# A change to a kernel

A Trainium2 kernel in raw Bass. Each change is traced through the code before it is run; then its result is given, and at the end why.

## The inputs

The reference program's inputs, by name, type and shape:

~~~text
x: float32 [8, 256, 1024]
ctx_4096: float32 [8, 256, 1024]
L0_attn_w_qkv: float32 [1024, 1536]
L0_attn_w_o: float32 [1024, 1024]
L0_xattn_Wq: float32 [1024, 1024]
L0_xattn_bq: float32 [1024]
L0_xattn_Wk: float32 [1024, 1024]
L0_xattn_bk: float32 [1024]
L0_ffn_qweight: int32 [8, 1024, 32]
L0_ffn_lut4: float32 [1024, 16]
L0_ffn_lut8: float32 [1024, 256]
L0_ffn_bias: float32 [1024]
~~~

## The kernel

This version passes the check below. Parts that the changes do not touch are left out, as marked.

~~~python
import itertools
import math
from contextlib import ExitStack
import numpy as np
import concourse.bass as bass
from concourse import mybir
F32, F32R, I32 = mybir.dt.float32, mybir.dt.float32r, mybir.dt.int32
ALU, ACT, AX = mybir.AluOpType, mybir.ActivationFunctionType, mybir.AxisListType
P = 128
BATCH, SEQ, D = 8, 256, 1024
TOK = BATCH * SEQ
TILES = TOK // P
KT = D // P
HEADS, KVH, HD = 32, 8, 32
# ... lines 15 to 28 left out
GROUPS = TOK // GROUP
FULL = GROUPS - 1
# ... lines 31 to 44 left out
def decoder_layer(nc, x, x_cols, ctx_in, ctx_cols, w_qkv, w_o, wq, bq, wk, bk, qweight, lut4, bias, rope, out):
# ... lines 46 to 53 left out
    with top:
# ... lines 55 to 112 left out
        def rot_tile(n, t):
            return (rot if n < PAIRS * FULL else rot_last)[:, n % 2, t, :]
# ... lines 115 to 119 left out
        wo_hi, wo_lo, wo_in = parts(a2, "wo", [P, KT, D])
# ... lines 121 to 179 left out
            sem("att_lo_ready"))
        wo_done, wo_pair, y1_part, y1_stats, y1_mv, y1_var, y1_rstd, y1_ready = (
            sem("wo_done"), sem("wo_pair"), sem("y1_part"), sem("y1_stats"), sem("y1_mv"), sem("y1_var"), sem("y1_rstd"), sem("y1_ready"))
        y1_ld, x1_stored = sems("y1_ld", 2), sems("x1_stored", 2)
        wk_ld, b_ld, wk_hi_ready, wk_lo_ready = sems("wk_ld", 2), sem("b_ld"), sem("wk_hi_ready"), sem("wk_lo_ready")
        bhi_ready, blo_ready, b_part_step, bA_done, bA_ready, b_spread, cD_ready = (
            sem("bhi_ready"), sem("blo_ready"), sem("b_part_step"), sem("bA_done"), sem("bA_ready"),
            sem("b_spread"), sem("cD_ready"))
        m_done, m_hi_ready, m_lo_ready, u_done, urow_ready, ubc_ready = (
            sem("m_done"), sem("m_hi_ready"), sem("m_lo_ready"), sem("u_done"), sem("urow_ready"), sem("ubc_ready"))
        ctx_ld, x1_ld = sem("ctx_ld"), sems("x1_ld", GT)
        cx_hi_ready, cx_lo_ready = sem("cx_hi_ready"), sem("cx_lo_ready")
        cT_ld, cT_hi_ready, cT_lo_ready, cT_lo2_ready = (
            sem("cT_ld"), sem("cT_hi_ready"), sem("cT_lo_ready"), sem("cT_lo2_ready"))
        x1ps_ready, x1ps_free, x1T_hi_ready = sem("x1ps_ready"), sem("x1ps_free"), sem("x1T_hi_ready")
        acc_done, acc_free, k_hi_ready = sem("acc_done"), sem("acc_free"), sem("k_hi_ready")
        cu_ready, cu_free, s_ready, d_ready, p2T_hi_ready = (
            sem("cu_ready"), sem("cu_free"), sem("s_ready"), sem("d_ready"), sem("p2T_hi_ready"))
        s2_main, s2_done, nmax2_raw, nmax2_ready, exp2_done, rinv2_ready, p2T_done, p2T_ready = (
            sem("s2_main"), sem("s2_done"), sem("nmax2_raw"), sem("nmax2_ready"), sem("exp2_done"), sem("rinv2_ready"),
            sem("p2T_done"), sem("p2T_ready"))
        y2_stats, y2_mv, y2_var, y2_rstd, y2_ready, x2_stored = (
            sem("y2_stats"), sem("y2_mv"), sem("y2_var"), sem("y2_rstd"), sem("y2_ready"), sems("x2_stored", GT))
        f_ld, bias_ld, x2_ld = sem("f_ld"), sem("bias_ld"), sems("x2_ld", 2)
        x2ps_ready, x2T_hi_ready, x2T_lo_ready, x2b_ready, ffn_done = (
            sem("x2ps_ready"), sem("x2T_hi_ready"), sem("x2T_lo_ready"), sem("x2b_ready"), sem("ffn_done"))
        y3_part, y3_stats, y3_mv, y3_var, y3_rstd, y3_ready, out_stored = (
            sem("y3_part"), sem("y3_stats"), sem("y3_mv"), sem("y3_var"), sem("y3_rstd"), sem("y3_ready"),
            sems("out_stored", 2))
        PAIR_BANK = ((bank[0], bank[1]), (bank[2], bank[3]))
        VBANK = (bank[4], bank[5])
        FBANK = (bank[6], bank[7])
        ORDER = [(g, c) for g in range(FULL) for c in range(PAIRS + 1)]
        PARTS_OF = {(g, c): ((1, 1, 0, 1, 1, 1), (1, 2, 1, 1, 1, 1), (1, 2, 1, 1, 1, 2))[g][c] for g, c in ORDER}
        PART_END = dict(zip(ORDER, itertools.accumulate(PARTS_OF[at] for at in ORDER)))
        DECODED_AT = {b: next(i for i, at in enumerate(ORDER) if PART_END[at] >= 4 * b + 4) for b in range(EARLY)}
        SPREAD_AT = {b: next(i for i, at in enumerate(ORDER) if PART_END[at] >= 4 * b + 1) for b in range(EARLY)}
        F_TURN = {ORDER[i + 2]: b for b, i in DECODED_AT.items() if i + 2 < len(ORDER)}
        LUT_LOAD = {ORDER[i]: b + 1 for b, i in DECODED_AT.items()}
        PLANES_LOAD = {ORDER[i + 1]: b + 1 for b, i in SPREAD_AT.items()}
        SUB = 3 * KVH
        LAG = 3
        PV_LAG = LAG + 2
        OUT_LAG = PV_LAG + 0
        SBANK = (bank[0], bank[1], bank[2])
        TBANK = (bank[3], bank[4])
        OBANK = bank[5]
        WBANK = (bank[6], bank[7])
# ... lines 228 to 243 stand in the diff
            return (0, 1) if pos == 0 else (2, 3) if pos == 1 else (0, 1, 2, 3)
        def probT_used(b, k):
            return 2 * (KVH * b + k // 3) - (2 if k % 3 == 0 else 1)
        def keys_of(pos):
            return 2 * P if pos < 2 else P
        X1PS, ACC, SPS = (bank[2], bank[3]), (bank[4], bank[5]), (bank[6], bank[7])
        def key_use(it):
            return it - 1 if it else ACC_USES - 3
        def att_use(t, half, last):
            return KT - 1 + 2 * t + half + (1 if t == GT - 1 and not last else 0)
        def use_of(g, i):
            return ACC_USES * g + i + 1
        def acc_bank(a, i):
            return ACC[use_of(a, i) % 2]
        X2PS, YPS = (bank[2], bank[3]), ((bank[0], bank[1]), (bank[4], bank[5]))
        block = top.enter_context(nc.Block())
        def wait(eng, s, value):
            if not (isinstance(value, int) and value <= 0):
                eng.wait_ge(s, value)
        def wait_alone(eng, s, value):
            wait(eng, s, value)
            eng.nop(nofuse=True)
        @block.sync
        def _(sp):
            def load_x(g, kt):
                if g:
                    sp.wait_ge(x_used, KT * (g - 1) + kt + 1)
                sp.dma_start(x_in[:, kt, :], x_cols[g * KT + kt, :, :]).then_inc(xw_ld[kt], 16)
            def load_planes(b):
                sp.dma_start(planes[:, :, :], qweight[0:BITS, bass.ds(b * P, P), :].rearrange("q o w -> o q w"))\
                  .then_inc(planes_ld, 16)
            def load_lut(b):
                sp.dma_start(lut[:, :], lut4[bass.ds(b * P, P), :]).then_inc(lut_ld, 16)
            for kt in range(KT):
                sp.dma_start(w_in[:, 0, kt, :], w_qkv[:, 0, kt, :]).then_inc(xw_ld[kt], 16)
                load_x(0, kt)
            for c in range(1, PAIRS + 1):
                sp.dma_start(w_in[:, c, :, :], w_qkv[:, c, :, :]).then_inc(w_ld[c - 1], 16)
                if c == 1:
                    sp.dma_start(tab[:, :, :], rope[:, :, :]).then_inc(tab_ld, 16)
                    load_planes(0)
                    load_lut(0)
            for i, v in enumerate((bq, bk)):
                with nc.allow_non_contiguous_dma(reason="two short vectors, once"):
                    sp.dma_start(b_raw[:, i, :], v.rearrange("(t p) -> p t", p=P)).then_inc(b_ld, 16)
            def store_pair(g, c):
                store_rows(PAIRS * g + c, c, slice(g * GROUP, (g + 1) * GROUP))
            def store_item(i):
                _, c, e = ITEMS[i]
                store_rows(item_pair(i), c, slice(FULL * GROUP + e * SEQ, FULL * GROUP + (e + 1) * SEQ))
# ... lines 294 to 308 left out
            def decode_loads(at):
                if at in F_TURN:
                    store_f(F_TURN[at])
                if at in PLANES_LOAD:
                    sp.wait_ge(codes_ready, 2 * PLANES_LOAD[at])
                    load_planes(PLANES_LOAD[at])
                if at in LUT_LOAD:
                    sp.wait_ge(pick_step, PICKS * LUT_LOAD[at])
                    load_lut(LUT_LOAD[at])
# ... lines 318 to 330 left out
            for g in range(FULL):
# ... lines 332 to 334 left out
                for kt in range(KT):
                    load_x(g + 1, kt)
                decode_loads((g, PAIRS - 2))
                store_pair(g, PAIRS - 2)
                decode_loads((g, PAIRS - 1))
                for j in range(2):
                    store_v(g, j)
                if g < FULL - 1:
                    decode_loads((g, PAIRS))
                store_pair(g, PAIRS - 1)
                if g == 0:
                    sp.wait_ge(r_stored[0], 64 * 3)
                    sp.wait_ge(r_stored[1], 64 * 2)
                    sp.wait_ge(v_stored, 32)
                    for unit in range(3):
                        load_unit(0, unit, False)
            decode_loads((FULL - 1, PAIRS))
            store_v(FULL, 0)
            store_v(FULL, 1)
            def load_wo(kts):
                for kt in kts:
                    sp.dma_start(wo_in[:, kt, :], w_o[kt * P:(kt + 1) * P, :]).then_inc(wo_ld, 16)
            def load_wq(dts):
                for dt in dts:
                    sp.dma_start(wq_in[:, dt, :], wq[dt * P:(dt + 1) * P, :]).then_inc(wq_ld, 16)
            def load_y1(b, st):
                if not isinstance(b, int) or b:
                    sp.wait_ge(x1_stored[st], 16 * b)
                sp.dma_start(y1[:, st, :], xt[bass.ds(b * SEQ + st * P, P), :]).then_inc(y1_ld[st], 16)
            def store_x1(b, st):
                sp.wait_ge(y1_ready, 2 * b + st + 1)
                sp.dma_start(x1_scr[bass.ds(b * SEQ + st * P, P), :], y1[:, st, :]).then_inc(x1_stored[st], 16)
            sp.wait_ge(fps_ready, 2 * EARLY)
            load_unit(0, 3, False)
            store_f(EARLY - 1)
            load_wo((2, 3))
            load_unit(0, 4)
            store_item(2)
            store_item(3)
            load_unit(0, 5)
            store_item(4)
            sp.wait_ge(b_done, item_pair(5) + 1)
            load_wo((4, 5))
            load_unit(0, 6)
            store_item(5)
            load_wo((6, 7))
            store_item(6)
            sp.wait_ge(b_done, item_pair(7) + 1)
# ... lines 383 to 397 stand in the diff
                    load_wq(range(4, KT))
                    for slot in range(2):
                        sp.wait_ge(r_stored[slot], 64 * ((LAST_PAIRS + 1 - slot) // 2))
                    sp.wait_ge(v_stored, 32 * GROUPS)
                    for st in range(2):
                        load_y1(0, st)
                if age >= 2:
                    store_x1(b - 2, 1)
                load_unit(b, 4)
                if age >= 2:
                    load_y1(b - 1, 1)
                for unit in range(5, KVH):
                    load_unit(b, unit)
                store_x1(b - 1, 0)
                if not last:
                    load_unit(b + 1, 0)
                load_y1(b, 0)
                if not last:
                    load_unit(b + 1, 1)
            stage2_batch(1, 1, False)
            with sp.Fori(2, BATCH - 1) as b:
                stage2_batch(b, 2, False)
            stage2_batch(BATCH - 1, 2, True)
            def load_wk(m):
                if m >= 2:
                    sp.wait_ge(u_done, m - 1)
                    sp.wait_ge(m_done, 2 * (m - 1))
                sp.dma_start(wk_in[:, m % 2, :, :], wk[:, m * P:(m + 1) * P].rearrange("(t p) c -> p t c", p=P))\
                  .then_inc(wk_ld[m % 2], 16)
            def load_ctx(g):
                for t in range(GT):
                    sp.dma_start(cx_in[:, t, :], cx[bass.ds(g * GROUP + t * P, P), :]).then_inc(ctx_ld, 16)
            def load_cols(g, dst):
                for kt in range(KT):
                    sp.dma_start(dst[:, kt, :], ctx_cols[bass.ds(g * KT + kt, 1), :, :].rearrange("o p s -> p (o s)"))\
                      .then_inc(cT_ld, 16)
            def load_x1(g, t):
                if not isinstance(g, int) or g:
                    sp.wait_ge(x2_stored[t], 16 * g)
                sp.dma_start(x1_st[:, t, :], x1_scr[bass.ds(g * GROUP + t * P, P), :]).then_inc(x1_ld[t], 16)
            def store_x2(g, t):
                sp.wait_ge(y2_ready, GT * g + t + 1)
                sp.dma_start(x2_scr[bass.ds(g * GROUP + t * P, P), :], x1_st[:, t, :]).then_inc(x2_stored[t], 16)
            sp.wait_ge(pv_done, 2 * KVH * BATCH)
            load_wk(0)
            load_wk(1)
            load_cols(0, cT_first)
            store_x1(BATCH - 2, 1)
# ... lines 446 to 510 left out
        def _(pe):
# ... lines 512 to 516 left out
                for h in range(2):
                    for i in range(4):
                        kt = 4 * h + i
                        mm = nc.tensor.transpose(banks[h][:, i * P:(i + 1) * P], src[:, kt * P:(kt + 1) * P], ident[:, :])
                    mm.then_inc(ready, 1)
            def turn_f(b, banks=FBANK):
                pe.wait_ge(pick_step, PICKS * b + PICKS)
                wait(pe, f_lo_ready, 2 * b)
                turn(decode_tiles(b)[1][:, :].bitcast(F32), banks, fps_ready)
            def qk_pair(g, c):
                n = PAIRS * g + c
                wait(pe, r_ready, n - 1)
                for kt in range(KT):
                    if g == 0 and c == 0:
                        pe.wait_ge(w_lo_ready, kt + 1)
                    if g == 0 and c == 1 and kt % 4 == 0:
                        pe.wait_ge(w_lo_ready, KT + kt // 4 + 1)
                    if g == 0 and c > 1 and kt % 4 == 0:
                        pe.wait_ge(w_lo2_ready, 2 * (c - 2) + kt // 4 + 1)
                    if c == 0:
                        pe.wait_ge(x_lo_ready, KT * g + kt + 1)
                    for half in range(2):
                        cols = slice(half * P, (half + 1) * P)
                        mm = product(PAIR_BANK[n % 2][half][:, :], w_hi[:, c, kt, cols], w_lo[:, c, kt, cols],
                                     x_hi[:, kt, :], x_lo[:, kt, :], kt == 0, kt == KT - 1)
                        if kt == KT - 1:
                            mm.then_inc((a_done, b_done)[half], 1)
            def values(g):
                wait(pe, v_copied, 2 * g)
                for kt in range(KT):
                    if g == 0 and kt % 4 == 0:
                        pe.wait_ge(w_lo2_ready, 2 * (PAIRS - 2) + kt // 4 + 1)
                    for t in range(GT):
                        o = VBANK[t // 2][:, t % 2 * KCOLS:(t % 2 + 1) * KCOLS]
                        toks = slice(t * P, (t + 1) * P)
                        for ps in range(3):
                            mm = nc.tensor.matmul(o, (x_lo if ps == 2 else x_hi)[:, kt, toks],
                                                  (w_lo if ps == 1 else w_hi)[:, PAIRS, kt, :],
                                                  start=kt == 0 and ps == 0 and t % 2 == 0,
                                                  stop=kt == KT - 1 and ps == 2 and t % 2 == 1, skip_group_check=True)
                    mm.then_inc(x_used, 1)
            for at in ORDER:
                if at[1] < PAIRS:
                    qk_pair(*at)
                else:
                    values(at[0])
                if at == (0, 0):
                    pe.wait_ge(consts_step, 4)
# ... lines 565 to 571 stand in the diff
                    o = WBANK[i % 2][:, side * SEQ:(side + 1) * SEQ]
                    if i == 0 and m == 0:
                        pe.wait_ge(f_lo_ready, 2 * (EARLY - 1))
                    if i == 0 and m % 6 == 0:
                        pe.wait_ge(x_lo_ready, KT * FULL + kt + 1)
                    if i in (2, 3) and m == 0:
                        pe.wait_ge(v_copied, 2 * FULL + i - 1)
                    if i > 3 and m == 0:
                        pe.wait_ge(r_ready, item_pair(i - 2) + 1)
                    if what == "values":
                        t = 2 * e + side
                        mm = nc.tensor.matmul(o, (x_lo if ps == 2 else x_hi)[:, kt, t * P:(t + 1) * P],
                                              (w_lo if ps == 1 else w_hi)[:, PAIRS, kt, :], start=m == 0, stop=m == ITEM_MMS - 1,
                                              skip_group_check=True)
                    else:
                        mm = nc.tensor.matmul(o, (w_lo if ps == 2 else w_hi)[:, c, kt, side * P:(side + 1) * P],
                                              (x_lo if ps == 1 else x_hi)[:, kt, e * SEQ:(e + 1) * SEQ], start=m == 0,
                                              stop=m == ITEM_MMS - 1, skip_group_check=True)
                    if m == ITEM_MMS - 1:
                        mm.then_inc(x_used if what == "values" else b_done, 1)
            def turn_last(h):
                pe.wait_ge(pick_step, PICKS * EARLY)
                pe.wait_ge(f_lo_ready, 2 * (EARLY - 1) + h)
                src = decode_tiles(EARLY - 1)[1][:, :].bitcast(F32)
                for i in range(4):
                    mm = nc.tensor.transpose(OBANK[:, i * P:(i + 1) * P], src[:, (4 * h + i) * P:(4 * h + i + 1) * P], ident[:, :])
                mm.then_inc(fps_ready, 1)
            def scores(b, k):
                u, pos, unit = SUB * b + k, k % 3, k // 3
                slot, o = unit % SLOTS, SBANK[pos]
                if pos == 0:
                    pe.wait_ge(unit_ld[slot], 7 * 16 * (KVH // SLOTS * b + unit // SLOTS + 1))
                wait(pe, exp_done, u - 2)
                if isinstance(u, int) and u < 3:
                    pe.wait_ge(r_ready, PAIRS * FULL)
                hs, keys = heads_of(pos), keys_of(pos)
                t0 = P if pos < 2 else 0
                for i, h in enumerate(hs):
                    mm = nc.tensor.matmul(o[:, i * keys:(i + 1) * keys], q3[slot][:, h, t0:t0 + P],
                                     k3[slot][:, 0:keys], start=i == 0, stop=i == len(hs) - 1, skip_group_check=True)
                mm.then_inc(s_done, 1)
            def turn_probs(b, k):
                u, pos = SUB * b + k, k % 3
                pe.wait_ge(prob_ready, u + 1)
                if isinstance(u, int) and u < 2:
                    pe.wait_ge(v_copied, 2 * FULL)
                taken(b, k - 2)
                tb = TBANK[k % 2]
                blocks = [(t, i) for t in range(keys_of(pos) // P) for i in range(len(heads_of(pos)))]
                for at, (t, i) in enumerate(blocks):
                    c = i * keys_of(pos) + t * P
                    mm = nc.tensor.transpose(tb[:, at * P:(at + 1) * P], prob[:, k % 4, c:c + P], ident[:, :])
                mm.then_inc(pT_done, 1)
            def taken(b, k):
                if isinstance(b, int) and SUB * b + k < 0:
# ... lines 627 to 676 left out
            def project_step(b, k, age):
                i = k - WO_STEP
                part = WO[len(WO) * (i % SUB) // SUB:len(WO) * (i % SUB + 1) // SUB]
# ... lines 680 to 683 left out
            def stage2_batch(b, age):
                for k in range(SUB):
                    scores(b, k)
                    if age == 0 and TURN_LAST.get(k) == 0:
# ... lines 688 to 690 left out
                    if age == 0 and TURN_LAST.get(k) == 1:
# ... lines 692 to 697 left out
            def late(b, k, what):
                what(b - 1, k + SUB) if k < 0 else what(b, k)
# ... lines 700 to 885 left out
        def _(act):
# ... lines 887 to 905 left out
            def rope_high(n):
                act.wait_ge(r_ready, n + 1)
                copy(rot_tile(n, 1).bitcast(F32R), rot_tile(n, 0))
                copy(rot_tile(n, 3).bitcast(F32R), rot_tile(n, 2)).then_inc(r_hi_ready, 1)
            def values_out(g, j):
                act.wait_ge(x_used, KT * (g + 1) if g < FULL else KT * FULL + j + 1)
                wait(act, v_stored, 16 * (2 * g + j))
                copy(v_st[:, :, :].rearrange("p t c -> p (t c)"), (VBANK if g < FULL else WBANK)[j][:, :]).then_inc(v_copied, 1)
# ... lines 914 to 919 left out
            for g, c in ORDER:
# ... lines 921 to 923 left out
                if c < PAIRS:
                    rope_high(PAIRS * g + c)
                else:
                    for kt in range(4, KT):
                        x_high(g + 1, kt)
                    values_out(g, 0)
                if g == 0 and c < 3:
                    w_high(c + 3)
                if (g, c) in F_TURN:
                    f_high(F_TURN[g, c])
                if c == PAIRS:
                    values_out(g, 1)
            def exponent(b, k):
                u, pos = SUB * b + k, k % 3
                act.wait_ge(nmax_ready, u + 1)
                wait(act, pT_done, u - 3)
                wait(act, rinv_ready, u - 3)
                keys, n = keys_of(pos), len(heads_of(pos))
                for i in range(n):
                    mm = nc.scalar.activation(prob[:, k % 4, i * keys:(i + 1) * keys], SBANK[pos][:, i * keys:(i + 1) * keys],
                                              ACT.Exp, bias=nmax[:, k % 4, i:i + 1], scale=-1.0,
                                              accum_out=rsum[:, k % 4, i:i + 1])
                mm.then_inc(exp_done, 1)
            def probs_out(b, k):
                u, pos = SUB * b + k, k % 3
                if pos == 1:
                    return
                act.wait_ge(pT_done, u + 1)
                wait(act, pv_done, probT_used(b, k))
                copy(probT[:, k % 4, :], TBANK[k % 2][:, :]).then_inc(pT_act, 1)
            def att_high(b, pair):
                if isinstance(b, int) and b == 0 and pair == 0:
                    for slot in range(2):
                        act.wait_ge(r_stored[slot], 64 * ((PAIRS * FULL + 1 - slot) // 2))
                wait(act, att_ready, KVH * b + 2 * pair + 2)
                if pair < 3:
                    wait(act, wo_pair, 3 * b + pair - 2)
                else:
                    wait(act, wo_done, 4 * b)
                copy(att_hi[:, 2 * pair:2 * pair + 2, :].rearrange("p k s -> p (k s)"),
                     att[:, 2 * pair:2 * pair + 2, :].rearrange("p k s -> p (k s)")).then_inc(att_hi_ready, 1)
            def late(b, k, what):
                what(b - 1, k + SUB) if k < 0 else what(b, k)
            def wq_high(dt, half):
                one = lambda w: w[:, bass.ds(dt, 1), half * BANK:(half + 1) * BANK]
                copy(one(wq_hi), one(wq_in)).then_inc(wq_hi_ready, 1)
            def wo_high(kt):
                act.wait_ge(wo_ld, 16 * KT)
# ... lines 972 to 981 stand in the diff
                        exponent(b, k)
                    else:
                        exponent(b, k)
# ... lines 985 to 992 stand in the diff
                        wo_high(WO_STEPS[age, k])
                    if age and k in WQ_HIGH_STEP:
                        act.wait_ge(wq_ld, 16 * KT)
                        wq_high(b - 1, WQ_HIGH_STEP[k])
            stage2_batch(0, 0)
            stage2_batch(1, 1)
            with act.Fori(2, BATCH) as b:
                stage2_batch(b, 2)
            for k in range(SUB - LAG, SUB):
                probs_out(BATCH - 1, k)
            for pair in (2, 3):
                att_high(BATCH - 1, pair)
            for half in range(2):
                wq_high(KT - 1, half)
            act.wait_ge(b_ld, 32)
            copy(b_hl[:, :, :, 0], b_raw[:, :, :]).then_inc(bhi_ready, 1)
            def wk_high(m, slot, uses):
                act.wait_ge(wk_ld[slot], 16 * uses)
                copy(wk_hi[:, slot, :, :], wk_in[:, slot, :, :]).then_inc(wk_hi_ready, 1)
            def m_high(m, slot, half):
                act.wait_ge(m_done, 2 * m + half + 1)
                copy(m_hi[:, bass.ds(m, 1), half * BANK:(half + 1) * BANK],
                     bank[2 * slot + half][:, :].unsqueeze(1)).then_inc(m_hi_ready, 1)
            def u_row(m):
                act.wait_ge(u_done, m + 1)
                copy(b_rows[0:2, 0, bass.ds(m * P, P)], bank[6][0:2, 0:P]).then_inc(urow_ready, 1)
            wk_high(0, 0, 1)
            wk_high(1, 1, 1)
            act.wait_ge(b_spread, 1)
            copy(cD[:, :], OBANK[:, 0:1]).then_inc(cD_ready, 1)
            for m in range(KT - 1):
                if m == KT - 2:
                    act.wait_ge(fps_ready, 2 * (BATCH - 1))
                for half in range(2):
                    m_high(m, m % 2, half)
                if m == 0:
                    u_row(0)
                if m in F_FOLD:
                    f_high(*F_FOLD[m])
                u_row(m + 1)
                if m < KT - 2:
                    wk_high(m + 2, m % 2, m // 2 + 2)
            act.wait_ge(pick_step, PICKS * BATCH)
            for half in range(2):
                act.wait_ge(b_spread, half + 3)
                copy(u_bc[:, half * BANK:(half + 1) * BANK], WBANK[half][:, :]).then_inc(ubc_ready, 1)
            def ctx_high(g, kt, src):
                if kt == 0:
# ... lines 1041 to 1134 left out
        def _(dve):
# ... lines 1136 to 1151 left out
            def rope_pair(n, c, even, odd):
                ty, seqs = 0 if c == PAIRS - 1 else 2, 2 if n < PAIRS * FULL else 1
                if n < PAIRS * FULL:
# ... lines 1155 to 1157 left out
                if n == PAIRS * FULL:
# ... lines 1159 to 1166 left out
                if n < PAIRS * FULL:
# ... lines 1168 to 1173 left out
            def rope_item(i):
                o = WBANK[i % 2]
                rope_pair(item_pair(i), ITEMS[i][1], o[:, 0:SEQ], o[:, SEQ:2 * SEQ])
            def decode(b):
# ... lines 1178 to 1197 left out
                def leaf(o, i, after=0):
                    at = count[0]
                    count[0] += 1
                    def go():
                        if at == 0:
# ... lines 1203 to 1215 left out
                def choose(o, bit, other):
                    at = count[0]
                    count[0] += 1
                    def go():
                        wait_alone(dve, pick_step, PICKS * b + at)
# ... lines 1221 to 1250 left out
            def maxima(b, k):
                u, pos = SUB * b + k, k % 3
# ... lines 1253 to 1260 left out
            def inverse(b, k):
                u, n = SUB * b + k, len(heads_of(k % 3))
# ... lines 1263 to 1265 left out
            def probs_out(b, k):
                u, pos = SUB * b + k, k % 3
                if pos == 1:
                    dve.wait_ge(pT_done, u + 1)
                    wait(dve, pv_done, probT_used(b, k))
                    nc.vector.tensor_copy(probT[:, k % 4, :], TBANK[k % 2][:, :]).then_inc(pT_dve, 1)
            def out_unit(b, k, behind):
                unit = k // 3
                if k % 3 == 2:
                    dve.wait_ge(pv_done, 2 * (KVH * b + unit + 1))
                    if behind:
                        dve.wait_ge(att_hi_ready, 4 * (b - 1) + unit // 2 + 1)
                    nc.vector.tensor_copy(att[:, unit, :], OBANK[:, 0:SEQ]).then_inc(att_ready, 1)
            def att_low(b, pair):
                dve.wait_ge(att_hi_ready, 4 * b + pair + 1)
                flat = lambda w: w[:, 2 * pair:2 * pair + 2, :].rearrange("p k s -> p (k s)")
                low(flat(att_lo), flat(att), flat(att_hi)).then_inc(att_lo_ready, 1)
            def add_part(b, g):
                st, half = g // 2, g % 2
                cols = slice(half * BANK, (half + 1) * BANK)
                dve.wait_ge(wo_done, 4 * b + g + 1)
                if half == 0:
                    dve.wait_ge(y1_ld[st], 16 * b + 16)
                nc.vector.tensor_tensor(y1[:, st, cols], WBANK[g % 2][:, :], y1[:, st, cols], ALU.add).then_inc(y1_part, 1)
                dve.wait_ge(y1_part, 4 * b + g + 1)
                nc.vector.bn_stats(st1[:, st, half, :], y1[:, st, cols]).then_inc(y1_stats, 1)
                if half == 1:
                    wait_alone(dve, y1_stats, 4 * b + g + 1)
                    nc.vector.bn_aggr(mv1[:, st, :], st1[:, st, :, :].rearrange("p h s -> p (h s)")).then_inc(y1_mv, 1)
                    dve.wait_ge(y1_mv, 2 * b + st + 1)
                    nc.vector.tensor_scalar_add(rs1[:, st, 0:1], mv1[:, st, 1:2], EPS).then_inc(y1_var, 1)
            def normalise(b, st):
                dve.wait_ge(y1_rstd, 2 * b + st + 1)
                nc.vector.tensor_scalar(y1[:, st, :], y1[:, st, :], mv1[:, st, 0:1], rs1[:, st, 1:2], ALU.subtract,
                                        ALU.mult).then_inc(y1_ready, 1)
            def late(b, k, what, *more):
                what(b - 1, k + SUB, *more) if k < 0 else what(b, k, *more)
            def stage2_batch(b, age):
                for k in range(SUB):
                    maxima(b, k)
                    if age or k >= 1:
                        late(b, k - 1, inverse)
                    if k in ADD_STEP and ADD_STEP[k][0] <= age:
                        add_part(b - ADD_STEP[k][0], ADD_STEP[k][1])
                    if age or k >= LAG:
                        late(b, k - LAG, probs_out)
                    if k >= OUT_LAG:
                        out_unit(b, k - OUT_LAG, age > 0)
                    elif age:
# ... lines 1315 to 1324 stand in the diff
                        kt = WO_STEPS[age, k - 1]
                        dve.wait_ge(wo_hi_ready, kt + 1)
                        low(wo_lo[:, kt, :], wo_in[:, kt, :], wo_hi[:, kt, :]).then_inc(wo_lo_ready, 1)
                    if k in NORM_STEP and NORM_STEP[k][0] <= age:
                        normalise(b - NORM_STEP[k][0], NORM_STEP[k][1])
            stage2_batch(0, 0)
            stage2_batch(1, 1)
            with dve.Fori(2, BATCH) as b:
                stage2_batch(b, 2)
            inverse(BATCH - 1, SUB - 1)
            for k in range(SUB, SUB + OUT_LAG):
                if k - LAG < SUB:
                    probs_out(BATCH - 1, k - LAG)
                out_unit(BATCH - 1, k - OUT_LAG, True)
            for pair in (1, 2, 3):
                att_low(BATCH - 1, pair)
            add_part(BATCH - 2, 3)
            normalise(BATCH - 2, 1)
            dve.wait_ge(b_ld, 32)
            nc.vector.tensor_tensor(b_prod[:, :], b_raw[:, 0, :], b_raw[:, 1, :], ALU.mult).then_inc(b_part_step, 1)
            dve.wait_ge(bhi_ready, 1)
            low(b_hl[:, :, :, 1], b_raw[:, :, :], b_hl[:, :, :, 0]).then_inc(blo_ready, 1)
            dve.wait_ge(b_part_step, 1)
            nc.vector.tensor_reduce(b_part[:, :], b_prod[:, :], axis=AX.X, op=ALU.add).then_inc(b_part_step, 1)
            def wk_low(m, slot):
                dve.wait_ge(wk_hi_ready, m + 1)
                low(wk_lo[:, slot, :, :], wk_in[:, slot, :, :], wk_hi[:, slot, :, :]).then_inc(wk_lo_ready, 1)
            def m_low(m, slot, half):
                dve.wait_ge(m_hi_ready, 2 * m + half + 1)
                row = lambda w: w[:, bass.ds(m, 1), half * BANK:(half + 1) * BANK]
                low(row(m_lo), bank[2 * slot + half][:, :].unsqueeze(1), row(m_hi)).then_inc(m_lo_ready, 1)
            wk_low(0, 0)
            wk_low(1, 1)
            for g in range(4):
                add_part(BATCH - 1, g)
                if g % 2:
                    normalise(BATCH - 1, g // 2)
            late_steps = [go for b in range(EARLY, BATCH) for part in decode(b) for go in part]
            def decode_late(first, n):
                for go in late_steps[first:first + n]:
                    go()
            decode_late(0, 5)
            m_low(0, 0, 0)
            decode_late(5, 5)
            m_low(0, 0, 1)
            decode_late(10, 5)
            for half, o in enumerate((bank[7], bank[4])):
                dve.wait_ge(bA_done, half + 1)
# ... lines 1373 to 1511 left out
        @block.gpsimd
        def _(pool):
            nc.gpsimd.memset(ident[:, :], 0.0)
            nc.gpsimd.memset(mask[:, :], 0.0)
            nc.gpsimd.memset(ones[:, :], 1.0)
            nc.gpsimd.memset(neg_half[:, :], -0.5).then_inc(consts_step, 1)
            pool.wait_ge(consts_step, 1)
            nc.gpsimd.affine_select(out=ident[:, :], in_=ident[:, :], compare_op=ALU.not_equal, fill=1.0, base=0,
                                    pattern=[[-1, P]], channel_multiplier=1).then_inc(consts_step, 1)
            nc.gpsimd.affine_select(out=mask[:, P:2 * P], in_=mask[:, P:2 * P], compare_op=ALU.is_ge, fill=MASKED, base=0,
                                    pattern=[[-1, P]], channel_multiplier=1).then_inc(consts_step, 1)
            pool.wait_ge(consts_step, 3)
            nc.gpsimd.tensor_copy(ones_r[:, :], ones[:, :]).then_inc(consts_step, 1)
            def w_low(c):
                for h in range(2):
                    pool.wait_ge(w_hi_ready, KT + 2 * (c - 1) + h + 1)
                    flat = lambda w: w[:, c, 4 * h:4 * h + 4, :].rearrange("p k s -> p (k s)")
                    nc.gpsimd.tensor_tensor(flat(w_lo), flat(w_in), flat(w_hi).bitcast(F32), ALU.subtract)\
                        .then_inc(w_lo2_ready, 1)
            def rope_low(n):
                tile = lambda t: rot_tile(n, t)
                pool.wait_ge(r_hi_ready, n + 1)
                if n + 1 < PAIRS * FULL:
                    pool.wait_ge(a_turned, n + 2)
                nc.gpsimd.tensor_tensor(tile(0), tile(0), tile(1), ALU.subtract)
                nc.gpsimd.tensor_tensor(tile(2), tile(2), tile(3), ALU.subtract).then_inc(r_lo_ready, 1)
            w_low(2)
            w_low(3)
            for g, c in ORDER:
                if c < PAIRS:
                    rope_low(PAIRS * g + c)
                if g == 0 and c < 2:
                    w_low(c + 4)
            def rstd1(b, st):
                pool.wait_ge(y1_var, 2 * b + st + 1)
                nc.gpsimd.tensor_tensor(rs1[:, st, 1:2], rs1[:, st, 0:1], neg_half[:, :], ALU.pow).then_inc(y1_rstd, 1)
            def scale_probs(b, k):
                u, pos = SUB * b + k, k % 3
                n, keys = len(heads_of(pos)), keys_of(pos)
                pool.wait_ge(rinv_ready, u + 1)
                pr = prob[:, k % 4, :].rearrange("p (h t) -> p h t", t=keys)
                nc.gpsimd.tensor_tensor(pr, pr, rinv[:, k % 4, 0:n].unsqueeze(2).to_broadcast([P, n, keys]), ALU.mult)\
                    .then_inc(prob_ready, 1)
            def wq_low(dt, half):
                one = lambda w: w[:, bass.ds(dt, 1), half * BANK:(half + 1) * BANK]
                pool.wait_ge(wq_hi_ready, 2 * dt + half + 1)
                nc.gpsimd.tensor_tensor(one(wq_lo), one(wq_in), one(wq_hi).bitcast(F32), ALU.subtract).then_inc(wq_lo_ready, 1)
            def stage2_batch(b, age):
                for k in range(SUB):
# ... lines 1561 to 1570 stand in the diff
            stage2_batch(1, 1)
            with pool.Fori(2, BATCH) as b:
                stage2_batch(b, 2)
            for half in range(2):
                wq_low(KT - 1, half)
            rstd1(BATCH - 2, 1)
            for st in range(2):
                rstd1(BATCH - 1, st)
            def context_by_u(g, a):
                pool.wait_ge(ctx_ld, 16 * GT * (g + 1))
                for t in range(GT):
                    if t:
                        natural_low(g, t - 1)
                    pool.wait_ge(cu_free, GT * g + t + 1)
                    nc.gpsimd.tensor_tensor(cu[:, :], cx_in[:, t, :], u_bc[:, :], ALU.mult).then_inc(cu_ready, 1)
            def ctx_low(g, kt, src):
                pool.wait_ge(cT_hi_ready, KT * g + kt + 1)
                nc.gpsimd.tensor_tensor(cT_lo[:, kt, :], src[:, kt, :], cT_hi[:, kt, :].bitcast(F32), ALU.subtract)\
                    .then_inc(cT_lo2_ready, 1)
            def natural_low(g, t):
                pool.wait_ge(cx_hi_ready, GT * g + t + 1)
                pool.wait_ge(cu_ready, GT * g + t + 1)
                nc.gpsimd.tensor_tensor(cx_lo[:, t, :], cx_in[:, t, :], cx_hi[:, t, :].bitcast(F32), ALU.subtract)\
                    .then_inc(cx_lo_ready, 1)
            def cross_group(g, a, last):
                context_by_u(g, a)
                natural_low(g, GT - 1)
                for t in range(GT):
                    if not last:
                        for kt in ((0, 1, 2), (3, 4, 5, 6, 7), (), ())[t]:
                            ctx_low(g + 1, kt, cT_in)
                    pool.wait_ge(y2_var, GT * g + t + 1)
                    nc.gpsimd.tensor_tensor(rv2[:, t, 1:2], rv2[:, t, 0:1], neg_half[:, :], ALU.pow).then_inc(y2_rstd, 1)
                    pool.wait_ge(y2_rstd, 2 * (GT * g + t) + 1)
                    nc.gpsimd.tensor_scalar(rv2[:, t, 2:3], mv2[:, t, 0:1], rv2[:, t, 1:2], -1.0, ALU.mult, ALU.mult)\
                        .then_inc(y2_rstd, 1)
            pool.wait_ge(ubc_ready, 2)
            pool.wait_ge(f_stored, 32 * BATCH)
            with pool.Fori(0, GROUPS // 2 - 1) as g2:
                cross_group(2 * g2, 0, False)
                cross_group(2 * g2 + 1, 1, False)
            cross_group(GROUPS - 2, 0, False)
            cross_group(GROUPS - 1, 1, True)
            pool.wait_ge(bias_ld, 16)
            with pool.Fori(0, BATCH) as b:
                for j in range(2):
                    n = 2 * b + j
                    pool.wait_ge(x2_ld[j], 16 * b + 16)
                    nc.gpsimd.tensor_tensor(x2b[:, j, :], x2_st[:, j, :], bias_bc[:, :], ALU.add).then_inc(x2b_ready, 1)
# ... lines 1620 to 1639 left out
~~~

## The check

Each version is built for the chip and then run in the instruction-level simulator with its race detector on. The run must end, and the outputs must be finite and agree with the reference within bounds. A version can fail by a data race, a semaphore race, a deadlock, NaN or inf, wrong values, a read of memory that it has not written, or a refusal by the build. The simulator fills memory that was never written with NaN and refuses most reads of bytes that still belong to an earlier tile. The race detector takes semaphore waits and drains, with what follows from them, as order. Queue order serves between TensorE's matmuls and transposes, except in the row-tile case below; on another engine it does not order a compute instruction's write after an earlier compute instruction's read, whatever the distance. It also counts as data races, when nothing orders them, two engines on one PSUM bank and 32-partition quadrant, reads included; two matmuls from different row tiles of one tiling mode into one bank and quadrant; and two Pool instructions in which different Q7 cores both read or both write the same 16 partitions, the cores being counted from each operand's start partition. A wait on an engine's compute instruction covers its earlier compute instructions. Most reads of SBUF or PSUM bytes last written under another tensor's name are refused, padding included.

## Change 1, to the kernel above

~~~diff
--- before.py
+++ after.py
@@ -228,16 +228,18 @@
         ITEMS = [("values", 0, j) for j in range(2)] + [("pair", c, e) for c in (0, 1, 4, 2, 3) for e in range(2)]
         ITEM_MMS = 6 * KT
         LAST_PAIRS = PAIRS * FULL + len(ITEMS) - 2
+        FILL_STEPS = 20
+        ITEM_DONE = {-(-(i + 1) * FILL_STEPS // len(ITEMS)): i for i in range(len(ITEMS))}
         def item_pair(i):
             return PAIRS * FULL + i - 2
-        TURN_LAST = {4: 0, 5: 1}
+        TURN_LAST = {3: 0, 4: 1}
         WO_STEP = 2
         ADD_STEP = {12: (1, 0), 14: (1, 1), 20: (1, 2), 2: (2, 3)}
         RSTD_STEP = {14: (1, 0), 2: (2, 1)}
         NORM_STEP = {16: (1, 0), 4: (2, 1)}
         SPLIT_STEP = {22: (0, 0), 23: (0, 1), 1: (1, 2), 5: (1, 3)}
         LOW_STEP = {23: (0, 0), 0: (1, 1), 2: (1, 2), 6: (1, 3)}
-        WO_STEPS = {(0, 18): 0, (0, 19): 1, (0, 20): 2, (0, 21): 3, (1, 1): 4, (1, 2): 5, (1, 3): 6, (1, 4): 7}
+        WO_STEPS = {(0, 16): 0, (0, 17): 1, (0, 18): 2, (0, 19): 3, (0, 21): 4, (0, 22): 5, (1, 0): 6, (1, 1): 7}
         WQ_HIGH_STEP, WQ_LOW_STEP = {9: 0, 12: 1}, {10: 0, 13: 1}
         F_FOLD = {1: (BATCH - 3, (bank[7], bank[4])), 4: (BATCH - 2, (bank[7], bank[4])), KT - 1: (BATCH - 1, (bank[0], bank[1]))}
         def heads_of(pos):
@@ -383,15 +385,15 @@
             load_unit(0, 7)
             load_wo((0, 1))
             store_item(7)
+            store_item(8)
             load_unit(1, 0)
-            store_item(8)
             store_item(9)
+            store_item(10)
             load_unit(1, 1)
-            store_item(10)
+            store_item(11)
             def stage2_batch(b, age, last):
                 load_unit(b, 2)
                 if age == 1:
-                    store_item(11)
                     load_wq(range(4))
                 load_unit(b, 3)
                 if age == 1:
@@ -565,7 +567,9 @@
                 if at in F_TURN:
                     turn_f(F_TURN[at])
             def fill(k):
-                for at in range(len(ITEMS) * ITEM_MMS * k // SUB, len(ITEMS) * ITEM_MMS * (k + 1) // SUB):
+                if k >= FILL_STEPS:
+                    return
+                for at in range(len(ITEMS) * ITEM_MMS * k // FILL_STEPS, len(ITEMS) * ITEM_MMS * (k + 1) // FILL_STEPS):
                     i, m = at // ITEM_MMS, at % ITEM_MMS
                     what, c, e = ITEMS[i]
                     kt, side, ps = m // 6, m // 3 % 2, m % 3
@@ -972,10 +976,8 @@
                 copy(wo_hi[:, kt, :], wo_in[:, kt, :]).then_inc(wo_hi_ready, 1)
             def stage2_batch(b, age):
                 for k in range(SUB):
-                    if age == 0 and k >= 7 and k % 2 == 1:
-                        rope_high(item_pair((k - 3) // 2))
-                    if age == 1 and k == 1:
-                        rope_high(item_pair(11))
+                    if age == 0 and ITEM_DONE.get(k - 1, 0) > 1:
+                        rope_high(item_pair(ITEM_DONE[k - 1]))
                     if age == 0:
                         if k >= LAG:
                             probs_out(b, k - LAG)
@@ -985,8 +987,8 @@
                         late(b, k - LAG, probs_out)
                     if k in SPLIT_STEP and SPLIT_STEP[k][0] <= age:
                         att_high(b - SPLIT_STEP[k][0], SPLIT_STEP[k][1])
-                    if age == 0 and k in (2, 4):
-                        values_out(FULL, k // 4)
+                    if age == 0 and ITEM_DONE.get(k, 2) < 2:
+                        values_out(FULL, ITEM_DONE[k])
                     if age == 0 and k in TURN_LAST:
                         f_high(EARLY - 1, (OBANK, OBANK), (TURN_LAST[k],))
                     if age < 2 and (age, k) in WO_STEPS:
@@ -1315,10 +1317,8 @@
                         out_unit(b - 1, k - OUT_LAG + SUB, False)
                     if k in LOW_STEP and LOW_STEP[k][0] <= age:
                         att_low(b - LOW_STEP[k][0], LOW_STEP[k][1])
-                    if age == 0 and k >= 6 and k % 2 == 0:
-                        rope_item((k - 2) // 2)
-                    if age == 1 and k == 0:
-                        rope_item(11)
+                    if age == 0 and ITEM_DONE.get(k, 0) > 1:
+                        rope_item(ITEM_DONE[k])
                     if age == 0 and k in TURN_LAST:
                         f_low(EARLY - 1, (OBANK, OBANK), (TURN_LAST[k],))
                     if age < 2 and (age, k - 1) in WO_STEPS:
@@ -1561,10 +1561,8 @@
                     if k in RSTD_STEP and RSTD_STEP[k][0] <= age:
                         rstd1(b - RSTD_STEP[k][0], RSTD_STEP[k][1])
                     scale_probs(b, k)
-                    if age == 0 and k >= 7 and k % 2 == 1:
-                        rope_low(item_pair((k - 3) // 2))
-                    if age == 1 and k == 1:
-                        rope_low(item_pair(11))
+                    if age == 0 and ITEM_DONE.get(k - 1, 0) > 1:
+                        rope_low(item_pair(ITEM_DONE[k - 1]))
                     if age and k in WQ_LOW_STEP:
                         wq_low(b - 1, WQ_LOW_STEP[k])
             stage2_batch(0, 0)
~~~

### Trace

1. Hunks in order.
 - Constants: `FILL_STEPS = 20`, `ITEM_DONE`; TURN_LAST moves from {4, 5} to {3, 4}; WO_STEPS moves earlier.
 - SP: stores 8, 10 and 11 move ahead of loads (1,0), (1,1) and (1,2).
 - PE `fill`: 20 steps instead of 24 (WBANK, x_used, b_done).
 - ACT: `rope_high` and `values_out` timing (rot_last, v_st, r_hi_ready, v_copied).
 - DVE: `rope_item` timing (WBANK, r_ready).
 - Pool: `rope_low` timing (r_lo_ready).

2. ITEM_DONE is the ceiling of 20(i+1)/12, giving {2:0, 4:1, 5:2, 7:3, 9:4, 10:5, 12:6, 14:7, 15:8, 17:9, 19:10, 20:11}. The keys are distinct, so no item is lost. A key s means that fill(s-1) has issued the item's last matmul.
 - ITEM_MMS = 48, so 576 matmuls at 28.8 per step.
 - fill(0) runs 0..27, fill(3) 86..114, fill(19) 547..575. The ranges abut and end at 576. Later calls return.

3. Filters. `ITEM_DONE.get(k, 2) < 2` is true at k=2 (item 0) and k=4 (item 1), the old steps for `values_out`. `ITEM_DONE.get(k, 0) > 1` gives items 2..11 once each on DVE at 5..20. ACT and Pool use k-1, so 6..21, and k=0 looks up -1 and gets 0. All lie inside 24 steps of age 0, so removing the age 1 calls drops no item, and item order stays ascending for the counting semaphores.

4. Does fill(0) reach a kt whose low part is not made? It now reaches m=27, kt=4, and waits `x_lo_ready, KT * FULL + kt + 1`. ACT makes highs 4..7 in the ORDER loop at `c == PAIRS`. DVE's `stage2_batch` contains no x low step, so no wait for a later DVE stage-2 step is introduced there. The low's own line is left out.

5. WBANK reuse: item i writes WBANK[i%2], last holding item i-2.
 - Item 2 starts at 96, in fill(3), and waits v_copied 2*FULL+1, from ACT step 2. Item 3 starts at 144, the first of fill(5), and waits for ACT step 4.
 - Item i>3 waits `r_ready, item_pair(i - 2) + 1`. Item 4 starts in fill(6), rope 2 at DVE 5. Item 5: fill(8), rope 3 at 7. Item 7: fill(11), rope 5 at 10. Item 9: fill(15), rope 7 at 14. Item 11: fill(18), rope 9 at 17.
 - The slack shrinks from two steps to one. DVE step s needs PE scores s, pT_done s-2 and pv of s-5. With PV_LAG = LAG + 2 these belong to PE step s or earlier (PE's calls are partly left out), so fill(s+1) waiting on DVE step s makes no circle.

6. SP order against rope reuse. Rope i overwrites the half of rot_last that rope i-2 filled, so store i-2 has to progress.
 - Pool finishes low parts at 6, 8, 10, 11, 13, 15, 16, 18, 20, 21 for items 2..11.
 - Loads between stores need slot release. KVH // SLOTS and the loads point to four slots, and a unit is weighted PV_LAG steps after its scores: unit 5 after PE step 10, 6 after 13, 7 after 16, (1,0) after 19, (1,1) after 22.
 - Their first uses are steps 15, 18, 21, then batch 1 steps 0 and 3.
 - `load_unit(1, 0)` now follows store 8 (about step 16), `load_unit(1, 1)` follows store 10 (about 20), and (1,2) follows store 11 (about 22). Each comes before its scores are required, and no store needs a later load. No deadlock.
 - Before rope 10 at 19, store 8 is issued after 16. Before rope 11 at 20, store 9 after 19. The exact r_stored wait in `rope_pair` is left out.

7. `load_wq(range(4))` used to follow store_item(11); it still does, with load (1,2) between. The r_stored and v_stored waits ahead of load_y1 remain.

8. TURN_LAST: `turn_last(0)` at PE step 3 now writes OBANK = bank[5], which is also VBANK[1], read by ACT in `values_out(FULL - 1, 1)`. turn_last waits only pick_step and f_lo_ready. The v_copied 2*FULL wait sits in `turn_probs` for u<2 and in fill's later waits; is it too late at step 3?
 - f_lo_ready 2*(EARLY-1) does not help: the parts add to 20, so EARLY = 5, and F_TURN puts b=3 at (2,4), before the last values_out on ACT.
 - However `scores(b, k)` comes first in the step, and scores(0,3) has `wait(pe, exp_done, u - 2)`, i.e. 1. ACT increments exp_done in stage 2, after its ORDER loop and thus after that copy. A wait on an engine's compute instruction covers its earlier compute instructions. Closed, by one step exactly: step 2 would wait for 0.

9. Second half at step 4: turn_last(1) waits f_lo_ready 2*(EARLY-1)+1, from DVE step 3's f_low behind ACT step 3's f_high. These need only PE step 3. ACT step 4 does values_out(FULL,1), whose x_used comes from fill(3), then f_high half 1. PV_LAG = 5 places the first OBANK accumulation no earlier than step 5, still after both halves; its wait is left out.

10. SP's `fps_ready, 2 * EARLY` then allows load_wo((2,3)). If those bytes overlay the values' weights, items 0 and 1 must be over: before step 4, PE has issued 115 matmuls, above 96. As the Trainium skill's tensor engine page states, matmuls start and complete in program order. Holds.

11. wo_high: what does ACT know before writing? Old kt 0..3 at 18..21 knew items 7, 8, 8, 9 through rope_high. New 16..19 know 8, 8, 9, 9, at least as much. Old kt 4 at (1,1) knew item 11; new kt 4 at (0,21) follows rope_high of item 11 at the head of step 21. kt 5..7 come later.
 - wo_ld 16*KT needs load_wo((0,1)), which SP issues after b_done of item 7, store 6 and load_unit(0, 7), about step 16. No circle.
 - wo_hi kt 4 now precedes att_high(0,0)'s r_stored waits at step 22, which formerly came first. Whether kt 4 of wo overlays the rot tiles is in left-out placement lines; nothing printed shows such an overlay.
 - DVE's lows at k-1 wait `wo_hi_ready, kt + 1` in order 0..7.

12. Pool: rope_low follows scale_probs at the same step with full-partition operands, the same core mapping as before. Engines and operands are unchanged.

13. Weighing: no printed line yields a certain fault. The riskiest access is the step-3 transpose into OBANK, closed by scores' exp_done wait. Remaining doubt lies in the overlays behind wo_hi and the hidden rope waits. The forecast is a pass.

Verdict before the run: it passes the check (chance of passing: 77 in 100).

### Result

The version passed the check. It also gave the right result on a Trainium2 chip.

## Why change 1 passed

A near version read memory that it had not written, or went out of bounds:

~~~text
RuntimeError: Attempt to read data for sbuf tensor wo_lo (id: 60) accessed memory that's potentially conflicting with
  - wo_in (line 62, 
~~~

From that version to this one:

~~~diff
--- before.py
+++ after.py
@@ -240,5 +240,5 @@
         SPLIT_STEP = {22: (0, 0), 23: (0, 1), 1: (1, 2), 5: (1, 3)}
         LOW_STEP = {23: (0, 0), 0: (1, 1), 2: (1, 2), 6: (1, 3)}
-        WO_STEPS = {(0, 16): 0, (0, 17): 1, (0, 18): 2, (0, 19): 3, (0, 21): 4, (0, 22): 5, (0, 23): 6, (1, 0): 7}
+        WO_STEPS = {(0, 16): 0, (0, 17): 1, (0, 18): 2, (0, 19): 3, (0, 21): 4, (0, 22): 5, (1, 0): 6, (1, 1): 7}
         WQ_HIGH_STEP, WQ_LOW_STEP = {9: 0, 12: 1}, {10: 0, 13: 1}
         F_FOLD = {1: (BATCH - 3, (bank[7], bank[4])), 4: (BATCH - 2, (bank[7], bank[4])), KT - 1: (BATCH - 1, (bank[0], bank[1]))}
~~~

The easiest place to break was the rule joining ACT's high parts to DVE's low parts of `w_o`. ACT looks up `(age, k) in WO_STEPS`; DVE looks up `(age, k - 1) in WO_STEPS`, one step later in the same batch. With `for k in range(SUB)` and SUB = 24, `k - 1` never exceeds 22, and at `k = 0` of age 1 it is -1. A key (0, 23) therefore gets a high part and no low part.

The near version had `(0, 23): 6`, so `low(wo_lo[:, kt, :], ...)` was never called for kt 6. Its message refuses a read of `wo_lo` whose bytes conflict with `wo_in`; likely this is slice 6, read in the projection. That reading code and the placement of the two tensors are left out.

This version has `(0, 22): 5, (1, 0): 6, (1, 1): 7`. DVE makes those lows at age 0 step 23 and at age 1 steps 1 and 2, so all eight slices are written. The kernel before the change also avoided step 23: its keys were (0, 18) to (0, 21) and (1, 1) to (1, 4). The deciding rule comes from the code; the message shows the refusal.

The trace in hindsight. The forecast was right. Its reasons cover the other risks: step 8 closes the early write to `OBANK` with `wait(pe, exp_done, u - 2)`, which is 1 at k = 3, and steps 2 and 5 recount correctly.

Step 11 passed over the real edge. It writes that "DVE's lows at k-1" run in order 0..7, but does not test that each key has a following DVE step in its batch.

The wo_hi overlay of step 11, the `r_stored` wait of step 6 and the OBANK wait of step 9 rest on left-out lines, as does the slot count of four, which is inferred. The pass shows that they raised nothing in the check; the chip run gave the right result.

To carry over. When a step table drives one engine at `k` and another at `k - 1` inside the same bounded loop, check for every moved key that the second lookup is reached; a key on the loop's last step drops the second engine's write.
